# A change to a kernel

A Trainium2 kernel in raw Bass. Each change is traced through the code before it is run; then its result is given, and at the end why.

## The inputs

The reference program's inputs, by name, type and shape:

~~~text
x: float32 [8, 128, 256]
ctx_2048: float32 [8, 128, 256]
L0_attn_Wq: float32 [2048, 256]
L0_attn_Wk: float32 [512, 256]
L0_attn_Wv: float32 [512, 256]
L0_attn_Wo: float32 [256, 2048]
L0_xattn_ssm_kernel: float32 [16, 256]
L0_xattn_D: float32 [16]
L0_ffn_W_gate: float32 [16, 256]
L0_ffn_W_qkv: float32 [768, 256]
~~~

## The kernel

This version passes the check below. Parts that the changes do not touch are left out, as marked.

~~~python
import concourse.bass as bass
from concourse import mybir
from contextlib import ExitStack
FP32 = mybir.dt.float32
BF16 = mybir.dt.bfloat16
FP32R = mybir.dt.float32r
ALU = mybir.AluOpType
ACT = mybir.ActivationFunctionType
AX = mybir.AxisListType
P = 128
NB = 8
D = 256
C = D // P
NG = 4
HG = 4
NH = NG * HG
BQ = 2
NQ = NB // BQ
TOK = BQ * P
NP = 2
UNITS = NQ * NP
STEPS = 4 * UNITS
XH = 16
HD = 8
NPAIR = HD * (HD + 1) // 2
PAIR_AT = [sum(HD - e for e in range(d)) for d in range(HD)]
FH = 16
FD = 16
FB = P // FD
FC = 4
CW = FC * FD
EPS = 1e-5
F_FIRST = 15
SLICE = C * 2 * P
ROPED = ["K", "Q0", "Q1", "Q2", "Q3"]
STAGED = ([("w", 0, i) for i in range(5)] + [("v", 0), ("v", 1)] + [("w", 1, i) for i in range(5)]
          + [("o", i) for i in range(NH // 2)])
STAGE = {piece: n for n, piece in enumerate(STAGED)}
RING = 4
SLOTS = []
for _a in range(STEPS):
    SLOTS.append(("A", _a))
    if _a >= F_FIRST:
        SLOTS.append(("F", _a - F_FIRST))
SLOTS += [("F", f) for f in range(STEPS - F_FIRST, FC * NB)]
NT = len(SLOTS)
AT = {slot: t for t, slot in enumerate(SLOTS)}
DONE_AT = [AT["A", 8 * (b // 2) + 5 + 2 * (b % 2)] + 1 for b in range(NB)]
def place(b):
    w = DONE_AT[b]
    if b < 2:
        return {"X1": (w + 1, 3), "MX": (w + 4, 1), "X2": (w + 4, 3), "GQ": (w + 5, 1), "KV": (w + 5, 2),
                "KT": (w + 6, 2)}
    g = max(w + 6, AT["F", FC * (b - 2) + FC - 1] - 2)
    return {"X1": (w + 2, 1), "MX": (w + 5, 1), "X2": (w + 6, 1), "GQ": (g, 2), "KV": (g, 3), "KT": (g + 2, 1)}
def placed(t, where):
    kind, n = SLOTS[t]
    out = []
    if kind == "A":
        u, k = divmod(n, 4)
        at = {(3, 1): ("K", u + 2), (3, 3): ("Q0", u + 2), (0, 1): ("Q1", u + 1), (0, 3): ("Q2", u + 1),
              (1, 1): ("Q3", u + 1)}.get((k, where))
        if at and at[1] < UNITS:
            out.append(at)
        if u % 2 == 1 and u + 1 < UNITS and (k, where) == (2, 3):
            out.append(("V", u // 2 + 1, 0))
        if u and u % 2 == 0 and (k, where) == (1, 3):
            out.append(("V", u // 2, 1))
        if n < XH // 2:
            out.append(("C", 2 * n + (where > 2), 1 - where % 2))
    for b in range(NB):
        out += [(name, b) for name, at in place(b).items() if at == (t, where)]
    return out
PLACES = (1, 2, 3, 4)
FRONT = ([(name, 0) for name in ROPED] + [("V", 0, 0), ("V", 0, 1), ("K", 1), ("Q0", 1)])
ITEMS = FRONT + [item for t in range(NT) for where in PLACES for item in placed(t, where)]
ITEM = {item: n for n, item in enumerate(ITEMS)}
BANK_OF = [n % 2 if n < len(FRONT) else int(item[0] not in ROPED + ["V", "KV"]) for n, item in enumerate(ITEMS)]
BEFORE = [max([m for m in range(n) if BANK_OF[m] == BANK_OF[n]], default=None) for n in range(len(ITEMS))]
def decoder_kernel(nc, xt_d, x_d, wkq_d, wv_d, wo_d, toep_d, dcoef_d, ctx_d, wf_d, cos_d, sin_d,
                   ident_d, anti_d, causal_d, blocks_d, ties_d, out_d):
    ctx = ExitStack()
    with ctx:
        def sb(name, shape, dt=FP32):
            return ctx.enter_context(nc.sbuf_tensor(name, shape, dt))
        def sem(name):
            return ctx.enter_context(nc.semaphore(name))
        x_raw = sb("x_raw", [P, C, TOK])
        x_hi = sb("x_hi", [P, C, TOK], FP32R)
        x_lo = sb("x_lo", [P, C, TOK], FP32R)
        x = sb("x", [P, NB, D])
        staged = sb("staged", [P, RING, SLICE])
        w_hi = sb("w_hi", [P, NP * 5, C, 2 * P], FP32R)
        w_lo = sb("w_lo", [P, NP * 5, C, 2 * P], FP32R)
        wv_hi = sb("wv_hi", [P, C, NG * P], FP32R)
        wv_lo = sb("wv_lo", [P, C, NG * P], FP32R)
        wo_hi = sb("wo_hi", [P, NH, D], FP32R)
        wo_lo = sb("wo_lo", [P, NH, D], FP32R)
        dcoef = sb("dcoef", [P, XH])
        y36 = sb("y36", [P, NB, C, XH, NPAIR])
        cos = sb("cos", [P, P])
        sin = sb("sin", [P, P])
        ident = sb("ident", [P, P])
        anti = sb("anti", [P, P])
        identb = sb("identb", [P, P], BF16)
        causal = sb("causal", [P, P], BF16)
        blocks = sb("blocks", [P, FC])
        ties = sb("ties", [P, FH])
        q_rope = sb("q_rope", [P, 2, HG, 2 * TOK])
        k_rope = sb("k_rope", [P, 2, 2 * TOK])
        v_tok = sb("v_tok", [P, BQ, NG * P])
        rot = sb("rot", [P, 3, 2 * TOK])
        neg_max = sb("neg_max", [P, 3, HG])
        den = sb("den", [P, 3, HG])
        rden = sb("rden", [P, 3, HG])
        prob = sb("prob", [P, 3, HG * P])
        probT = sb("probT", [P, 2, HG * P])
        head_hi = sb("head_hi", [P, 2, HG * P], FP32R)
        head_lo = sb("head_lo", [P, 2, HG * P], FP32R)
        stats_of = [sb(f"stats{n}", [P, 6]) for n in (1, 2, 3)]
        mean_var_of = [sb(f"mean_var{n}", [P, 2]) for n in (1, 2, 3)]
        var_eps_of = [sb(f"var_eps{n}", [P, 1]) for n in (1, 2, 3)]
        rstd_of = [sb(f"rstd{n}", [P, 1]) for n in (1, 2, 3)]
        half_pow = sb("half_pow", [P, 1])
        kv = sb("kv", [P, 2, C, 2 * NB, NPAIR])
        prod = kv[:, :, :, :, :].rearrange("p n c a k -> p (n c a k)")[:, 0:C * XH * HD * HD].rearrange(
            "p (a j i) -> p a j i", j=HD, i=HD)
        ctxT = sb("ctxT", [P, C, XH * NB, HD])
        wf = ctxT[:, :, :, :].rearrange("p c a i -> p (c a i)")[:, 0:C * (3 * D + FH)].rearrange(
            "p (c n) -> p c n", c=C)
        toep_at = nc.sbuf_base
        toep = sb("toep", [P, 2, 2, D])
        qf = nc.alloc_sbuf_tensor_at("qf", [P, 2, FC, P], FP32R, offset=toep_at)
        scratch = staged[:, :, :].rearrange("p r n -> p (r n)")
        kv_masked = scratch[:, 0:2 * D].rearrange("p (n d h) -> p n d h", n=2, h=FH)
        qmix = scratch[:, 2 * D:4 * D].rearrange("p (r n) -> p r n", r=2)
        mixT = scratch[:, 4 * D:6 * D].rearrange("p (r n) -> p r n", r=2)
        x2T = scratch[:, 6 * D:7 * D]
        krep = scratch[:, 7 * D:7 * D + P].rearrange("p (h d) -> p h d", d=FD)
        ksT = scratch[:, 7 * D + P:8 * D]
        causal_raw = mixT[:, 0, 0:P]
        kblock = sb("kblock", [P, 2, 2, FC, P], FP32R)
        ksT_hi = sb("ksT_hi", [P, P], FP32R)
        ksT_lo = sb("ksT_lo", [P, P], FP32R)
# ... lines 145 to 159 left out
        bank = [ctx.enter_context(nc.psum_tensor(f"bank{i}", [P, 512], FP32)) for i in range(8)]
        ring_bank = [bank[0], bank[1]]
        score_bank = [bank[2], bank[3], bank[7]]
        turn_bank, value_bank, acc_bank = bank[4], bank[5], bank[6]
        in_xt = sem("in_xt")
        in_trig = sem("in_trig")
# ... lines 166 to 230 left out
        def step_of(a):
            u, k = divmod(a, 4)
            return u, k // 2, k % 2
        def ring_of(item):
            return ring_bank[BANK_OF[ITEM[item]]]
        def wait_item(eng, item):
            eng.wait_ge(item_done, ITEM[item] + 1)
        def rope_count(u, name):
            return 5 * u + ROPED.index(name) + 1
        DVE_UNITS = UNITS
        def wait_rope(eng, count):
            if count <= 5 * DVE_UNITS:
                eng.wait_ge(rope_dve_done, count)
            else:
                eng.wait_ge(rope_pool_done, count - 5 * DVE_UNITS)
        def rope_out(u, name):
            if name == "K":
                return k_rope[:, u % 2, :]
            return q_rope[:, u % 2, int(name[1]), :]
        def wait_copied(eng, t):
            kind, n = SLOTS[t]
            if kind == "A":
                eng.wait_ge(copied_a, n + 1)
            else:
                eng.wait_ge(copied_f, n + 1)
        def wait_evicted(eng, t):
            kind, n = SLOTS[t]
            if kind == "A":
                eng.wait_ge(head_lo_done, n + 1)
            else:
                eng.wait_ge(y_copied, n + 1)
        def products(eng, b, distances):
            q = qmix[:, b % 2, :].rearrange("p (a i) -> p a i", i=HD)
            pr = prod[:, :, :, :].rearrange("p a j i -> p a (j i)")
            y = y36[:, b, :, :, :].rearrange("p c h n -> p (c h) n")
            for d in distances:
                at, n = PAIR_AT[d], HD - d
                last = eng.tensor_tensor(pr[:, :, d * HD:d * HD + (n - 1) * (HD + 1) + 1:HD + 1],
                                         y[:, :, at:at + n], q[:, :, 0:n], ALU.mult)
                if d:
                    last = eng.tensor_tensor(pr[:, :, d:d + (n - 1) * (HD + 1) + 1:HD + 1],
                                             y[:, :, at:at + n], q[:, :, d:HD], ALU.mult)
            return last
        NEAR, FAR = range(0, 3), range(3, HD)
        def pairs(eng, a, distances):
            src = ctxT[:, :, 2 * a * NB:(2 * a + 2) * NB, :]
            for d in distances:
                at, n = PAIR_AT[d], HD - d
                last = eng.tensor_tensor(kv[:, a % 2, :, :, at:at + n], src[:, :, :, 0:n], src[:, :, :, d:HD],
                                         ALU.mult)
            return last
        block = ctx.enter_context(nc.Block())
        @block.sync
        def _(sp):
            def load_stage(n):
                if n >= RING:
                    sp.wait_ge(stage_lo_done, n - RING + 1)
                piece = STAGED[n]
                if piece[0] == "w":
                    src = wkq_d[:, 5 * piece[1] + piece[2], :]
                elif piece[0] == "v":
                    src = wv_d[:, piece[1], :]
                else:
                    src = wo_d[:, piece[1], :]
                sp.dma_start(staged[:, n % RING, :], src).then_inc(in_stage[n % RING], 16)
            def load_toep(a):
                if a >= 2:
                    wait_item(sp, ("C", 2 * (a - 2) + 1, 1))
                sp.dma_start(toep[:, a % 2, :, :], toep_d[:, 2 * a:2 * a + 2, :]).then_inc(in_toep[a % 2], 16)
            def load_xt(s):
                if s:
                    sp.wait_ge(x_lo_done, s)
                sp.dma_start(x_raw[:, :, :], xt_d[:, s, :, :]).then_inc(in_xt, 16)
# ... lines 304 to 336 left out
            sp.dma_start(wf[:, :, :], wf_d).then_inc(in_ffn, 16)
            sp.wait_ge(stage_lo_done, len(STAGED))
            sp.dma_start(causal_raw, causal_d).then_inc(in_ffn, 16)
            sp.dma_start(blocks[:, :], blocks_d).then_inc(in_ffn, 16)
# ... lines 341 to 347 left out
        def _(pe):
            def ring_free(item):
                if BEFORE[ITEM[item]] is None:
                    return
                old = ITEMS[BEFORE[ITEM[item]]]
                name, args = old[0], old[1:]
                if name in ROPED:
                    pe.wait_ge(cos_done, rope_count(args[0], name))
                elif name == "V":
                    pe.wait_ge(v_done, 2 * args[0] + args[1] + 1)
                elif name == "C":
                    pe.wait_ge(conv_done, 2 * args[0] + args[1] + 1)
                elif name == "X1":
                    pe.wait_ge(qmix_done, args[0] + 1)
                elif name == "MX":
                    pe.wait_ge(ln2[0], args[0] + 1)
                elif name == "X2":
                    pe.wait_ge(x2copy_done, args[0] + 1)
                elif name == "GQ":
                    pe.wait_ge(qf_lo_done, args[0] + 1)
                elif name == "KV":
                    pe.wait_ge(masked_done, args[0] + 1)
                else:
                    pe.wait_ge(kscopy_done, args[0] + 1)
            def three(out, of_w, of_x, first=False):
                for n in range(3):
                    if first and n == 1:
                        pe.wait_ge(x_lo_done, 1)
                    if first and n == 2:
                        pe.wait_ge(stage_lo_done, 1)
                    for c in range(C):
                        last = pe.matmul(out, of_w(n, c), of_x(n, c), start=(c + n == 0),
                                         stop=(c == C - 1 and n == 2))
                return last
            def project(name, u):
                p, i = u % 2, ROPED.index(name)
                out = ring_of((name, u))
                if u < 2:
                    pe.wait_ge(stage_hi_done, STAGE["w", p, i] + 1)
                    if (u, i) != (0, 0):
                        pe.wait_ge(stage_lo_done, STAGE["w", p, i] + 1)
                if i == 0 and p == 0 and u:
                    pe.wait_ge(x_lo_done, u // 2 + 1)
                for half in range(2):
                    cols = slice(half * P, (half + 1) * P)
                    last = three(out[:, half * TOK:(half + 1) * TOK],
                                 lambda n, c: (w_lo if n == 2 else w_hi)[:, 5 * p + i, c, cols],
                                 lambda n, c: (x_lo if n == 1 else x_hi)[:, c, :],
                                 first=(u == 0 and i == 0 and half == 0))
                last.then_inc(item_done, 1)
            def project_v(s, bi):
                if s == 0 and bi == 0:
                    pe.wait_ge(stage_lo_done, STAGE["v", 1] + 1)
                toks = slice(bi * P, (bi + 1) * P)
                three(ring_of(("V", s, bi))[:, :],
                      lambda n, c: (x_lo if n == 1 else x_hi)[:, c, toks],
                      lambda n, c: (wv_lo if n == 2 else wv_hi)[:, c, :]).then_inc(item_done, 1)
            def conv(head, lb):
                a, hh = head // 2, head % 2
                if hh == 0 and lb == 0:
                    pe.wait_ge(kv_near_done, a + 1)
                    pe.wait_ge(kv_far_done, a + 1)
# ... lines 410 to 417 left out
            def turn_x(name, b, src):
                for c in range(C):
                    last = pe.transpose(ring_of((name, b))[:, c * P:(c + 1) * P], src[:, c * P:(c + 1) * P],
                                        ident[:, :])
                last.then_inc(item_done, 1)
            def gate_query(b):
                out = ring_of(("GQ", b))
                pe.wait_ge(x2copy_done, b + 1)
                if b == 0:
# ... lines 427 to 435 left out
            def kv_project(b):
                for c in range(C):
                    last = pe.matmul(ring_of(("KV", b))[:, :], x2T[:, c * P:(c + 1) * P], wf[:, c, D:3 * D],
                                     start=(c == 0), stop=(c == C - 1))
                last.then_inc(item_done, 1)
            def key_turn(b):
                pe.wait_ge(krep_done, b + 1)
                pe.transpose(ring_of(("KT", b))[:, 0:P], krep[:, :, :].rearrange("p h d -> p (h d)"),
                             ident[:, :]).then_inc(item_done, 1)
            def fill(item):
                name, n = item[0], item[1]
                ring_free(item)
                if name in ROPED:
                    project(name, n)
                elif name == "V":
                    project_v(n, item[2])
                elif name == "C":
                    conv(n, item[2])
                elif name == "X1":
                    pe.wait_ge(ln1[5], n + 1)
                    turn_x("X1", n, x[:, n, :])
                elif name == "MX":
                    pe.wait_ge(mixT_done, n + 1)
                    turn_x("MX", n, mixT[:, n % 2, :])
                elif name == "X2":
                    pe.wait_ge(ln2[5], n + 1)
                    turn_x("X2", n, x[:, n, :])
                elif name == "GQ":
                    gate_query(n)
                elif name == "KV":
                    kv_project(n)
                else:
                    key_turn(n)
            def fills(t, where):
                for item in placed(t, where):
                    fill(item)
            def scores(t):
                kind, n = SLOTS[t]
                out = score_bank[t % 3]
                if t >= 3:
                    pe.wait_ge(exp_done, t - 2)
                if kind == "A":
                    u, bi, gi = step_of(n)
                    wait_rope(pe, rope_count(u, "Q1" if gi == 0 else "Q3"))
                    for h in range(HG):
                        at = (h % 2) * TOK + bi * P
                        last = pe.matmul(out[:, h * P:(h + 1) * P],
                                         q_rope[:, u % 2, 2 * gi + h // 2, at:at + P],
                                         k_rope[:, u % 2, gi * TOK + bi * P:gi * TOK + bi * P + P],
                                         start=True, stop=True)
                else:
                    b, c = divmod(n, FC)
                    if n == 0:
                        pe.wait_ge(mask_done, 1)
# ... lines 490 to 495 left out
                    last = pe.matmul(out[:, :].rearrange("p (h k) -> p h k", k=P), identb[:, :],
                                     causal[:, :].unsqueeze(1).to_broadcast([P, FC, P]),
                                     start=False, stop=True)
                last.then_inc(scores_done, 1)
            def turn(t):
                kind, n = SLOTS[t]
                if kind == "A":
                    pe.wait_ge(norm_done, n + 1)
                else:
                    pe.wait_ge(exp_done, t + 1)
                if t:
                    wait_copied(pe, t - 1)
                for h in range(HG):
                    last = pe.transpose(turn_bank[:, h * P:(h + 1) * P], prob[:, t % 3, h * P:(h + 1) * P],
                                        ident[:, :])
                last.then_inc(turn_done, 1)
            def values(t):
                kind, n = SLOTS[t]
                wait_copied(pe, t)
                if t:
                    wait_evicted(pe, t - 1)
                if kind == "A":
                    u, bi, gi = step_of(n)
                    g = 2 * (u % 2) + gi
                    if u % 2 == 0 and gi == 0:
                        pe.wait_ge(v_done, BQ * (u // 2) + bi + 1)
                    last = pe.matmul(value_bank[:, :], v_tok[:, bi, g * P:(g + 1) * P], probT[:, t % 2, :],
                                     start=True, stop=True)
                else:
                    b, c = divmod(n, FC)
                    if c == 0:
                        pe.wait_ge(vext_done, b + 1)
# ... lines 528 to 532 left out
            def output(a):
                u, bi, gi = step_of(a)
                s, g = u // 2, 2 * (u % 2) + gi
                pe.wait_ge(head_lo_done, a + 1)
                if s == 0 and bi == 0:
                    pe.wait_ge(stage_lo_done, STAGE["o", 2 * g + 1] + 1)
                if gi == 0 and a:
                    pe.wait_ge(acc_done, a // 2)
                for h in range(HG):
                    own = slice(h * P, (h + 1) * P)
                    for n, (hp, wp) in enumerate(((head_hi, wo_hi), (head_hi, wo_lo), (head_lo, wo_hi))):
                        last = pe.matmul(acc_bank[:, 0:D], hp[:, a % 2, own], wp[:, HG * g + h, :],
                                         start=(gi + h + n == 0), stop=(gi == 1 and h == HG - 1 and n == 2))
                last.then_inc(wo_done, 1)
            pe.wait_ge(x_hi_done, 1)
            fill(("K", 0))
            fill(("Q0", 0))
            fill(("Q1", 0))
            fill(("Q2", 0))
            scores(0)
            fill(("Q3", 0))
            fill(("V", 0, 0))
            scores(1)
            fill(("V", 0, 1))
            scores(2)
            fill(("K", 1))
            pe.wait_ge(in_ident, 16)
            turn(0)
            fill(("Q0", 1))
            for t in range(NT):
                if t + 3 < NT:
                    scores(t + 3)
                fills(t, 1)
                if t + 1 < NT:
                    turn(t + 1)
                fills(t, 2)
                values(t)
                fills(t, 3)
                if t and SLOTS[t - 1][0] == "A":
                    output(SLOTS[t - 1][1])
                fills(t, 4)
        @block.scalar
        def _(act):
            for n in range(3):
                act.dma_start(staged[:, n, :], wkq_d[:, n, :]).then_inc(in_stage[n], 16)
            def split_x(s):
                act.wait_ge(in_xt, 16 * s + 16)
                if s:
                    wait_item(act, ("Q3", 2 * s - 1))
                    wait_item(act, ("V", s - 1, 1))
                act.copy(x_hi[:, :, :], x_raw[:, :, :]).then_inc(x_hi_done, 1)
            def split_stage(n):
                piece = STAGED[n]
                src = staged[:, n % RING, :]
                act.wait_ge(in_stage[n % RING], 16 * (n // RING) + 16)
                if piece[0] == "w":
                    dst = w_hi[:, 5 * piece[1] + piece[2], :, :].rearrange("p c n -> p (c n)")
                elif piece[0] == "v":
                    dst = wv_hi[:, piece[1], :]
                else:
                    dst = wo_hi[:, 2 * piece[1]:2 * piece[1] + 2, :].rearrange("p h n -> p (h n)")
                act.copy(dst, src).then_inc(stage_hi_done, 1)
            def rotate(name, u):
                count = rope_count(u, name)
                src = ring_of((name, u))
                wait_item(act, (name, u))
                if count > 3:
                    wait_rope(act, count - 3)
                H2 = P // 2
                own = rot[:, (count - 1) % 3, :]
                act.copy(own[0:H2, :], src[H2:P, :])
                act.copy(own[H2:P, :], src[0:H2, :]).then_inc(rot_done, 1)
            def copy_v(s, bi):
                wait_item(act, ("V", s, bi))
                if s:
                    act.wait_ge(values_done, AT["A", 8 * (s - 1) + 4 + 2 * bi + 1] + 1)
                act.copy(v_tok[:, bi, :], ring_of(("V", s, bi))[:, :]).then_inc(v_done, 1)
            def conv_copy(head, lb):
                wait_item(act, ("C", head, lb))
                act.copy(y36[:, :, lb, head, :],
                         ring_of(("C", head, lb))[:, 0:NB * NPAIR].rearrange("p (b n) -> p b n", b=NB)
                         ).then_inc(conv_done, 1)
            def exps(t):
# ... lines 616 to 618 left out
                for h in range(HG):
                    own = slice(h * P, (h + 1) * P)
                    if SLOTS[t][0] == "A":
                        last = act.activation(prob[:, t % 3, own], score_bank[t % 3][:, own], ACT.Exp,
                                              bias=neg_max[:, t % 3, h:h + 1],
                                              accum_out=den[:, t % 3, h:h + 1])
                    else:
                        last = act.activation(prob[:, t % 3, own], score_bank[t % 3][:, own], ACT.Exp,
                                              bias=neg_max[:, t % 3, h:h + 1])
                last.then_inc(exp_done, 1)
            def copy_prob(t):
                act.wait_ge(turn_done, t + 1)
                if t >= 2:
                    act.wait_ge(values_done, t - 1)
                act.copy(probT[:, t % 2, :], turn_bank[:, :]).then_inc(copied_f, 1)
            def evict_values(t):
                kind, n = SLOTS[t]
                act.wait_ge(values_done, t + 1)
                if kind == "A":
                    if n >= 2:
                        act.wait_ge(wo_done, n - 1)
                    act.copy(head_hi[:, n % 2, :], value_bank[:, :]).then_inc(head_hi_done, 1)
                else:
                    b, c = divmod(n, FC)
                    if c == 0 and b >= 2:
                        act.wait_ge(ynorm_done, b - 1)
                    act.copy(ysum[:, b % 2, FC * c:FC * c + FC, :],
                             value_bank[:, 0:FC * (FD + 1)].rearrange("p (h d) -> p h d", h=FC)
                             ).then_inc(y_copied, 1)
            def mix_query(b):
                wait_item(act, ("X1", b))
                if b == 0:
                    act.wait_ge(stage_lo_done, len(STAGED))
                if b >= 2:
                    act.wait_ge(prod_done, b - 1)
                act.copy(qmix[:, b % 2, :], ring_of(("X1", b))[:, 0:D]).then_inc(qmix_done, 1)
            def x2_copy(b):
                wait_item(act, ("X2", b))
                if b:
                    wait_item(act, ("KV", b - 1))
                act.copy(x2T, ring_of(("X2", b))[:, 0:D]).then_inc(x2copy_done, 1)
            def gate_copy(b):
                wait_item(act, ("GQ", b))
                if b:
                    act.wait_ge(gscore_done, b)
                act.mul(gate[:, :], ring_of(("GQ", b))[:, D:D + FH], -1.0).then_inc(gate_done, 1)
            def query_hi(b):
                if b >= 2:
                    act.wait_ge(scores_done, AT["F", FC * (b - 2) + FC - 1] + 1)
                queries = ring_of(("GQ", b))[:, 0:D].rearrange("p (n t) -> p n t", t=P)
                for r in range(2):
                    own = slice(CW * r, CW * (r + 1))
                    last = act.mul(qf[own, b % 2, r::2, :], queries[own, :, :], FD ** -0.5)
                last.then_inc(qf_hi_done, 1)
            def gate_exp(b):
                act.wait_ge(gneg_done, b + 1)
                if b:
                    act.wait_ge(gprob_done, b)
                act.activation(gexp[:, :], gate[:, :], ACT.Exp, bias=gneg[:, 0:1], scale=-1.0,
                               accum_out=gsum[:, 0:1]).then_inc(gexp_done, 1)
            def key_copy(b):
                wait_item(act, ("KT", b))
                if b:
                    act.wait_ge(kblock_lo_done, b)
                act.copy(ksT, ring_of(("KT", b))[:, 0:P])
                act.copy(ksT_hi[:, :], ring_of(("KT", b))[:, 0:P]).then_inc(kscopy_done, 1)
            def block_keys_hi(b):
                act.wait_ge(kscopy_done, b + 1)
                if b == 0:
                    act.wait_ge(in_ffn, 64)
                if b >= 2:
                    act.wait_ge(scores_done, AT["F", FC * (b - 2) + FC - 1] + 1)
                for c in range(FC):
                    last = act.activation(kblock[:, b % 2, 0, c, :], ksT_hi[:, :].bitcast(FP32), ACT.Copy,
                                          scale=blocks[:, c:c + 1])
                last.then_inc(kblock_hi_done, 1)
            def take(item):
                name, n = item[0], item[1]
                if name in ROPED:
                    rotate(name, n)
                elif name == "V":
                    copy_v(n, item[2])
                elif name == "C":
                    conv_copy(n, item[2])
                elif name == "X1":
                    mix_query(n)
                elif name == "X2":
                    x2_copy(n)
                elif name == "GQ":
                    gate_copy(n)
                    query_hi(n)
                elif name == "KT":
                    key_copy(n)
                    block_keys_hi(n)
            def takes(t, where):
                for item in placed(t, where):
                    take(item)
            split_x(0)
# ... lines 717 to 737 left out
            rotate("Q0", 1)
            for t in range(NT):
                takes(t, 1)
                if t == 0:
                    split_stage(10)
                    split_stage(11)
                if t + 1 < NT and SLOTS[t + 1][0] == "F":
                    copy_prob(t + 1)
                if t + 3 < NT:
                    exps(t + 3)
                takes(t, 2)
                evict_values(t)
                takes(t, 3)
                takes(t, 4)
                for b in range(NB):
                    if t == place(b)["KV"][0]:
                        gate_exp(b)
                if t < 4:
                    split_stage(12 + 2 * t)
                    split_stage(13 + 2 * t)
                for s in range(1, NQ):
                    if t == AT["A", 8 * s - 6]:
                        split_x(s)
        @block.vector
        def _(dve):
            dve.memset(half_pow[:, :], -0.5)
            dve.memset(vext[:, :, FD:FD + 1], 1.0).then_inc(const_set, 1)
            def split_x(s):
                dve.wait_ge(x_hi_done, s + 1)
                dve.tensor_tensor(x_lo[:, :, :], x_raw[:, :, :], x_hi[:, :, :].bitcast(FP32), ALU.subtract
                                  ).then_inc(x_lo_done, 1)
            def split_stage(n):
                piece = STAGED[n]
                src = staged[:, n % RING, :]
                if piece[0] == "w":
                    own = 5 * piece[1] + piece[2]
                    hi, lo = (w[:, own, :, :].rearrange("p c n -> p (c n)") for w in (w_hi, w_lo))
                elif piece[0] == "v":
                    hi, lo = wv_hi[:, piece[1], :], wv_lo[:, piece[1], :]
                else:
                    heads = slice(2 * piece[1], 2 * piece[1] + 2)
                    hi, lo = (w[:, heads, :].rearrange("p h n -> p (h n)") for w in (wo_hi, wo_lo))
                dve.wait_ge(stage_hi_done, n + 1)
                dve.tensor_tensor(lo, src, hi.bitcast(FP32), ALU.subtract).then_inc(stage_lo_done, 1)
            def four(t_ap):
                return t_ap.rearrange("p (b t) -> p b t", t=P)
            def take_cos(name, u):
                count = rope_count(u, name)
                dve.wait_ge(rot_done, count)
                if u >= 2:
                    last = 3 if name == "K" else 2 + int(name[1]) // 2
                    dve.wait_ge(scores_done, AT["A", 4 * (u - 2) + last] + 1)
                dve.tensor_tensor(four(rope_out(u, name)), four(ring_of((name, u))[:, :]),
                                  cos[:, :].unsqueeze(1).to_broadcast([P, 4, P]), ALU.mult
                                  ).then_inc(cos_done, 1)
            def add_sin(name, u):
                count = rope_count(u, name)
                dve.wait_ge(cos_done, count)
                dve.wait_ge(sin_done, count)
                dve.tensor_tensor(rope_out(u, name), rope_out(u, name), rot[:, (count - 1) % 3, :], ALU.add
                                  ).then_inc(rope_dve_done, 1)
            def add_skip(a):
                dve.wait_ge(in_toep[a % 2], 16 * (a // 2) + 16)
                for hh in range(2):
                    last = dve.scalar_tensor_tensor(toep[:, a % 2, hh, 0:P], anti[:, :],
                                                    dcoef[:, 2 * a + hh:2 * a + hh + 1],
                                                    toep[:, a % 2, hh, 0:P], ALU.mult, ALU.add)
                last.then_inc(toep_done, 1)
            def row_max(t):
                dve.wait_ge(scores_done, t + 1)
                dve.tensor_reduce(neg_max[:, t % 3, :],
                                  score_bank[t % 3][:, :].rearrange("p (h k) -> p h k", h=HG),
                                  axis=AX.X, op=ALU.max, negate=True).then_inc(max_done, 1)
            def invert(t):
                dve.wait_ge(exp_done, t + 1)
                dve.reciprocal(rden[:, t % 3, :], den[:, t % 3, :]).then_inc(rden_done, 1)
            def copy_prob(t):
                dve.wait_ge(turn_done, t + 1)
                if t >= 2:
                    dve.wait_ge(values_done, t - 1)
                dve.tensor_copy(probT[:, t % 2, :], turn_bank[:, :]).then_inc(copied_a, 1)
            def head_low(a):
                dve.wait_ge(head_hi_done, a + 1)
                dve.tensor_tensor(head_lo[:, a % 2, :], value_bank[:, :], head_hi[:, a % 2, :].bitcast(FP32),
                                  ALU.subtract).then_inc(head_lo_done, 1)
            def accumulate(a):
                u, bi, gi = step_of(a)
                b = BQ * (u // 2) + bi
                dve.wait_ge(wo_done, a + 1)
                if a == 1:
                    dve.wait_ge(in_x, 16)
                dve.tensor_tensor(x[:, b, :], acc_bank[:, 0:D], x[:, b, :], ALU.add).then_inc(acc_done, 1)
            def first_stats(b):
                dve.wait_ge(acc_done, 4 * (b // BQ) + 3 + b % BQ)
                dve.bn_stats(stats_of[0][:, :], x[:, b, :]).then_inc(ln1[1], 1)
            def pairs_near(a):
                if a >= 2:
                    wait_item(dve, ("C", 2 * (a - 2) + 1, 1))
                pairs(dve, a, range(0, 4)).then_inc(kv_near_done, 1)
            def norm_stats(n, ln, b, src):
                dve.wait_ge(ln[0], b + 1)
                dve.bn_stats(stats_of[n][:, :], src).then_inc(ln[1], 1)
            def norm_aggr(n, ln, b):
                dve.wait_ge(ln[1], b + 1)
                dve.bn_aggr(mean_var_of[n][:, :], stats_of[n][:, :]).then_inc(ln[2], 1)
            def norm_eps(n, ln, b):
                dve.wait_ge(ln[2], b + 1)
                dve.tensor_scalar(var_eps_of[n][:, :], mean_var_of[n][:, 1:2], EPS, None, ALU.add
                                  ).then_inc(ln[3], 1)
            def norm_apply(n, ln, b, src, out):
                dve.wait_ge(ln[4], b + 1)
                dve.tensor_scalar(out, src, mean_var_of[n][:, 0:1], rstd_of[n][:, 0:1],
                                  ALU.subtract, ALU.mult).then_inc(ln[5], 1)
            def mix_sum(b):
                dve.wait_ge(prod_done, b + 1)
                if b >= 2:
                    wait_item(dve, ("MX", b - 2))
                dve.tensor_reduce(mixT[:, b % 2, :], prod[:, :, :, :], axis=AX.X, op=ALU.add
                                  ).then_inc(mixT_done, 1)
            def add_mix(b):
                wait_item(dve, ("MX", b))
                dve.tensor_tensor(x[:, b, :], ring_of(("MX", b))[:, 0:D], x[:, b, :], ALU.add
                                  ).then_inc(ln2[0], 1)
                norm_stats(1, ln2, b, x[:, b, :])
            def query_lo(b):
                dve.wait_ge(qf_hi_done, b + 1)
                queries = ring_of(("GQ", b))[:, 0:D].rearrange("p (n t) -> p n t", t=P)
                for r in range(2):
                    own, other = slice(CW * r, CW * (r + 1)), slice(CW * (1 - r), CW * (2 - r))
                    last = dve.scalar_tensor_tensor(qf[other, b % 2, r::2, :], queries[own, :, :], FD ** -0.5,
                                                    qf[own, b % 2, r::2, :].bitcast(FP32),
                                                    ALU.mult, ALU.subtract)
                last.then_inc(qf_lo_done, 1)
            def gating(b):
# ... lines 872 to 878 left out
                dve.wait_ge(gscore_done, b + 1)
                dve.tensor_reduce(gbest[:, 0:1], gscore[:, :], axis=AX.X, op=ALU.max
                                  ).then_inc(gbest_done, 1)
                dve.wait_ge(gbest_done, b + 1)
                dve.tensor_scalar(chosen[:, :], gscore[:, :], gbest[:, 0:1], None, ALU.is_equal
                                  ).then_inc(chosen_done, 1)
            def masked(b):
                dve.wait_ge(chosen_done, b + 1)
                wait_item(dve, ("KV", b))
                dve.tensor_tensor(kv_masked[:, :, :, :],
                                  ring_of(("KV", b))[:, :].rearrange("p (n d h) -> p n d h", n=2, h=FH),
                                  chosen[:, :].unsqueeze(1).unsqueeze(2).to_broadcast([P, 2, FD, FH]),
                                  ALU.mult).then_inc(masked_done, 1)
            def share(b):
# ... lines 893 to 898 left out
                if b:
                    wait_item(dve, ("KT", b - 1))
                dve.tensor_copy(krep[:, :, :], kv_shared[:, 0, :].unsqueeze(1).to_broadcast([P, FB, FD])
                                ).then_inc(krep_done, 1)
# ... lines 903 to 905 left out
            def y_scale(b):
                dve.wait_ge(y_copied, FC * b + FC)
                dve.reciprocal(yden[:, :], ysum[:, b % 2, :, FD]).then_inc(yden_done, 1)
                dve.wait_ge(yden_done, b + 1)
                dve.tensor_tensor(ynorm[:, :, :], ysum[:, b % 2, :, 0:FD],
                                  yden[:, :].unsqueeze(2).to_broadcast([P, FH, FD]), ALU.mult
                                  ).then_inc(ynorm_done, 1)
            def add_ffn(b):
                dve.wait_ge(ynorm_done, b + 1)
                dve.tensor_tensor(y_flat, y_flat, x[:, b, :], ALU.add).then_inc(ln3[0], 1)
                norm_stats(2, ln3, b, y_flat)
            def take(item):
                name, n = item[0], item[1]
                if name in ROPED:
                    take_cos(name, n)
                elif name == "MX":
                    add_mix(n)
                elif name == "GQ":
                    query_lo(n)
                    gating(n)
                elif name == "KV":
                    masked(n)
            def takes(t, where):
                for item in placed(t, where):
                    take(item)
            def sums(t, where):
                for item in placed(t, where):
                    if item[0] in ROPED and item[1] < DVE_UNITS:
                        add_sin(*item)
            split_x(0)
# ... lines 936 to 957 left out
            add_skip(0)
            split_stage(7)
            invert(0)
            row_max(1)
            split_stage(8)
            invert(1)
            row_max(2)
            take_cos("K", 1)
            copy_prob(0)
            split_stage(9)
            take_cos("Q0", 1)
            add_sin("K", 1)
            add_sin("Q0", 1)
            for t in range(NT):
                kind, n = SLOTS[t]
                ends = [b for b in range(NB) if t == DONE_AT[b] + 1]
                mixes = [b for b in range(NB) if t == place(b)["MX"][0]]
                shares = [b for b in range(NB) if t == place(b)["KV"][0] + 1]
                outs = [b for b in range(NB) if t == AT["F", FC * b + FC - 1] + 1]
                if t + 2 < NT and SLOTS[t + 2][0] == "A":
                    invert(t + 2)
                for a in range(1, STEPS, 2):
                    if t == AT["A", a] + 2:
                        accumulate(a)
                for b in ends:
                    first_stats(b)
                if t + 3 < NT:
                    row_max(t + 3)
                for b in ends:
                    norm_aggr(0, ln1, b)
                for b in shares:
                    share(b)
                for b in ends:
                    norm_eps(0, ln1, b)
                if t + 1 < NT and SLOTS[t + 1][0] == "A":
                    copy_prob(t + 1)
                takes(t, 1)
                if t == 0:
                    split_stage(10)
                    split_stage(11)
                for b in ends:
                    norm_apply(0, ln1, b, x[:, b, :], x[:, b, :])
                for b in mixes:
                    norm_aggr(1, ln2, b)
                takes(t, 2)
                for b in mixes:
                    norm_eps(1, ln2, b)
                sums(t, 1)
                for b in outs:
                    y_scale(b)
                if kind == "A":
                    head_low(n)
                for b in mixes:
                    norm_apply(1, ln2, b, x[:, b, :], x[:, b, :])
                for b in outs:
                    add_ffn(b)
                takes(t, 3)
                for b in outs:
                    norm_aggr(2, ln3, b)
                for b in range(NB):
                    if t == place(b)["MX"][0] - 1:
                        mix_sum(b)
                for b in outs:
                    norm_eps(2, ln3, b)
                if kind == "A" and n + 1 < XH // 2:
                    pairs_near(n + 1)
                    add_skip(n + 1)
                sums(t, 3)
                if t < 4:
                    split_stage(12 + 2 * t)
                    split_stage(13 + 2 * t)
                for s in range(1, NQ):
                    if t == AT["A", 8 * s - 6]:
                        split_x(s)
                if t == AT["A", XH // 2]:
                    dve.wait_ge(in_ffn, 64)
                    dve.wait_ge(in_ident, 16)
                    dve.tensor_copy(causal[:, :], causal_raw)
                    dve.tensor_copy(identb[:, :], ident[:, :]).then_inc(mask_done, 1)
                for b in outs:
                    norm_apply(2, ln3, b, y_flat, x[:, b, :])
            b = NB - 1
            y_scale(b)
            add_ffn(b)
            norm_aggr(2, ln3, b)
            norm_eps(2, ln3, b)
            norm_apply(2, ln3, b, y_flat, x[:, b, :])
        @block.gpsimd
        def _(pool):
            def times_sin(name, u):
                count = rope_count(u, name)
                own = rot[:, (count - 1) % 3, :]
                pool.wait_ge(rot_done, count)
                pool.tensor_tensor(own.rearrange("p (b t) -> p b t", t=P), own.rearrange("p (b t) -> p b t", t=P),
                                   sin[:, :].unsqueeze(1).to_broadcast([P, 4, P]), ALU.mult
                                   ).then_inc(sin_done, 1)
                if u >= DVE_UNITS:
                    pool.wait_ge(cos_done, count)
                    pool.wait_ge(sin_done, count)
                    pool.tensor_tensor(rope_out(u, name), rope_out(u, name), own, ALU.add
                                       ).then_inc(rope_pool_done, 1)
            def pairs_far(a):
                if a >= 2:
                    wait_item(pool, ("C", 2 * (a - 2) + 1, 1))
                pairs(pool, a, range(4, HD)).then_inc(kv_far_done, 1)
            def normalize(t):
                n = SLOTS[t][1]
                pool.wait_ge(rden_done, n + 1)
                own = prob[:, t % 3, :].rearrange("p (h k) -> p h k", h=HG)
                pool.tensor_tensor(own, own, rden[:, t % 3, :].unsqueeze(2).to_broadcast([P, HG, P]),
                                   ALU.mult).then_inc(norm_done, 1)
            def power(n, ln, b):
                pool.wait_ge(ln[3], b + 1)
                pool.tensor_tensor(rstd_of[n][:, :], var_eps_of[n][:, :], half_pow[:, :], ALU.pow
                                   ).then_inc(ln[4], 1)
            def mix_products(b, distances):
                if distances[0] == 0:
                    pool.wait_ge(qmix_done, b + 1)
                    if b == 0:
                        wait_item(pool, ("C", XH - 1, 1))
                        pool.wait_ge(conv_done, 2 * XH)
                    else:
                        pool.wait_ge(mixT_done, b)
                last = products(pool, b, distances)
                if distances[-1] == HD - 1:
                    last.then_inc(prod_done, 1)
            def block_keys_lo(b):
                if b == 0:
                    pool.wait_ge(in_ffn, 64)
                pool.wait_ge(kscopy_done, b + 1)
                pool.tensor_tensor(ksT_lo[:, :], ksT, ksT_hi[:, :].bitcast(FP32), ALU.subtract
                                   ).then_inc(ks_lo_done, 1)
                if b >= 2:
                    pool.wait_ge(scores_done, AT["F", FC * (b - 2) + FC - 1] + 1)
                pool.wait_ge(ks_lo_done, b + 1)
                pool.tensor_tensor(kblock[:, b % 2, 1, :, :],
                                   ksT_lo[:, :].bitcast(FP32).unsqueeze(1).to_broadcast([P, FC, P]),
                                   blocks[:, :].unsqueeze(2).to_broadcast([P, FC, P]), ALU.mult
                                   ).then_inc(kblock_lo_done, 1)
            def takes(t, where):
                for item in placed(t, where):
                    if item[0] in ROPED:
                        times_sin(*item)
            pool.wait_ge(in_trig, 32)
            for name in ROPED:
                times_sin(name, 0)
            pool.wait_ge(in_ctx, 16)
# ... lines 1105 to 1109 left out
            times_sin("Q0", 1)
            for t in range(NT):
                kind, n = SLOTS[t]
                if t + 2 < NT and SLOTS[t + 2][0] == "A":
                    normalize(t + 2)
                for b in range(NB):
                    if t == DONE_AT[b] + 1:
                        power(0, ln1, b)
                takes(t, 1)
                for b in range(NB):
                    if t == place(b)["MX"][0]:
                        power(1, ln2, b)
                takes(t, 3)
                for b in range(NB):
                    if t == AT["F", FC * b + FC - 1] + 1:
                        power(2, ln3, b)
                for b in range(NB):
                    if t == DONE_AT[b] + 2:
                        mix_products(b, NEAR)
                    if t == DONE_AT[b] + 3:
                        mix_products(b, FAR)
                    if t == place(b)["KT"][0]:
                        block_keys_lo(b)
                if kind == "A" and n + 1 < XH // 2:
                    pairs_far(n + 1)
            power(2, ln3, NB - 1)
def _layouts(a):
# ... lines 1137 to 1139 left out
    L = {}
# ... lines 1141 to 1160 left out
    root = float(P) ** -0.25
    sign = np.where(np.arange(P) < P // 2, -1.0, 1.0)[:, None]
    L["cos"] = (np.cos(angle).astype(np.float64) * root).astype(f)
    L["sin"] = (np.sin(angle).astype(np.float64) * root * sign).astype(f)
    L["ident"] = np.eye(P, dtype=f)
    L["anti"] = np.eye(P, dtype=f)[::-1]
    L["causal"] = np.where(np.tril(np.ones((P, P))) > 0, 0.0, -1e30).astype(f)
    L["blocks"] = (np.arange(P)[:, None] % CW // FD == np.arange(FC)[None, :]).astype(f)
    L["ties"] = np.broadcast_to(np.arange(FH, 0, -1).astype(f)[None, :], (P, FH))
    return {k: np.ascontiguousarray(v) for k, v in L.items()}
def kernel(**inputs):
    import concourse.bacc as bacc
# ... lines 1173 to 1176 left out
    for name, a in _layouts(inputs).items():
        arrays[f"in_{name}"] = a
        args.append(nc.dram_tensor(f"in_{name}", a.shape, mybir.dt.from_np(a.dtype),
                                   kind="ExternalInput").ap())
    out = nc.dram_tensor("out", (NB, P, D), FP32, kind="ExternalOutput").ap()
    decoder_kernel(nc, *args, out)
    result = run_bass_kernel_spmd(nc, [arrays], core_ids=[0])
    return result.results[0]["out"]
~~~

## The check

Each version is built for the chip and then run in the instruction-level simulator with its race detector on. The run must end, and the outputs must be finite and agree with the reference within bounds. A version can fail by a data race, a semaphore race, a deadlock, NaN or inf, wrong values, a read of memory that it has not written, or a refusal by the build. The simulator fills memory that was never written with NaN and refuses most reads of bytes that still belong to an earlier tile.

## Change 1, to the kernel above

~~~diff
--- before.py
+++ after.py
@@ -30,7 +30,7 @@
 FC = 4
 CW = FC * FD
 EPS = 1e-5
-F_FIRST = 15
+F_FIRST = 18
 SLICE = C * 2 * P
 ROPED = ["K", "Q0", "Q1", "Q2", "Q3"]
 STAGED = ([("w", 0, i) for i in range(5)] + [("v", 0), ("v", 1)] + [("w", 1, i) for i in range(5)]
@@ -49,10 +49,10 @@
 def place(b):
     w = DONE_AT[b]
     if b < 2:
-        return {"X1": (w + 1, 3), "MX": (w + 4, 1), "X2": (w + 4, 3), "GQ": (w + 5, 1), "KV": (w + 5, 2),
-                "KT": (w + 6, 2)}
-    g = max(w + 6, AT["F", FC * (b - 2) + FC - 1] - 2)
-    return {"X1": (w + 2, 1), "MX": (w + 5, 1), "X2": (w + 6, 1), "GQ": (g, 2), "KV": (g, 3), "KT": (g + 2, 1)}
+        return {"X1": (w + 2, 2), "MX": (w + 5, 1), "X2": (w + 6, 2), "GQ": (w + 6, 4), "KV": (w + 7, 2),
+                "KT": (w + 8, 2)}
+    g = max(w + 9, AT["F", FC * (b - 2) + FC - 1] - 1) if b < NB - 2 else w + 7
+    return {"X1": (w + 2, 1), "MX": (g - 2, 1), "X2": (g - 1, 2), "GQ": (g, 2), "KV": (g + 1, 1), "KT": (g + 2, 2)}
 def placed(t, where):
     kind, n = SLOTS[t]
     out = []
@@ -75,7 +75,26 @@
 FRONT = ([(name, 0) for name in ROPED] + [("V", 0, 0), ("V", 0, 1), ("K", 1), ("Q0", 1)])
 ITEMS = FRONT + [item for t in range(NT) for where in PLACES for item in placed(t, where)]
 ITEM = {item: n for n, item in enumerate(ITEMS)}
-BANK_OF = [n % 2 if n < len(FRONT) else int(item[0] not in ROPED + ["V", "KV"]) for n, item in enumerate(ITEMS)]
+def fill_banks():
+    own, free, clock = [], [0, 0], 0
+    def fill(item):
+        nonlocal clock
+        length, held = {"V": (14, 7), "C": (4, 6), "KV": (9, 9), "GQ": (7, 20)}.get(
+            item[0], (14, 21) if item[0] in ROPED else (3, 6))
+        bank = int(free[1] < free[0])
+        clock = max(clock, free[bank]) + length
+        free[bank] = clock + held
+        own.append(bank)
+    for item in FRONT:
+        fill(item)
+    for t in range(NT):
+        clock += 9
+        for where, length in zip(PLACES, (4, 9, 14 if t and SLOTS[t - 1][0] == "A" else 0, 0)):
+            for item in placed(t, where):
+                fill(item)
+            clock += length
+    return own
+BANK_OF = fill_banks()
 BEFORE = [max([m for m in range(n) if BANK_OF[m] == BANK_OF[n]], default=None) for n in range(len(ITEMS))]
 def decoder_kernel(nc, xt_d, x_d, wkq_d, wv_d, wo_d, toep_d, dcoef_d, ctx_d, wf_d, cos_d, sin_d,
                    ident_d, anti_d, causal_d, blocks_d, ties_d, out_d):
~~~

### Trace

1. The diff, hunk by hunk.
 - `F_FIRST = 18`: alters `SLOTS`, `AT`, `DONE_AT`, `NT`, and so slot-indexed waits (`scores_done`, `exp_done`, `turn_done`, `values_done`).
 - `place(b)`: moves X1, MX, X2, GQ, KV and KT to new (slot, where) pairs. For b < 2, GQ now has where = 4. For b >= 2 the anchor g changes, and MX and X2 hang off g. This touches mixT, x2T, qf, kblock and the ring banks.
 - `fill_banks()` replaces the `BANK_OF` expression. Ring banks 0 and 1 are handed out by a modelled clock; `BEFORE` follows from that.

2. Slot numbers. A0 to A18 sit at t = 0 to 18, F0 at 19, A19 at 20, F1 at 21, A20 at 22, F2 at 23, A21 at 24, F3 at 25. A31 is at 44, F13 at 45, F14 at 46 and F31 at 63, so NT = 64 as before. `DONE_AT` becomes 6, 8, 14, 16, 25, 29, 41, 45.

3. Placements.
 - b=0 (w=6): X1 (8,2), MX (11,1), X2 (12,2), GQ (12,4), KV (13,2), KT (14,2).
 - b=1 (w=8): X1 (10,2), MX (13,1), X2 (14,2), GQ (14,4), KV (15,2), KT (16,2).
 - b=2 (w=14): g = max(23, 25-1) = 24, so X1 (16,1), MX (22,1), X2 (23,2), GQ (24,2), KV (25,1), KT (26,2).
 - b=3 (w=16): g = max(25, 33-1) = 32, MX (30,1).
 - b=7 (w=45): g = 52, GQ (52,2), KT (54,2).

4. Are the keys ready before the F scores? `scores(t + 3)` puts block 0's first F scores (slot 19) at loop trip 16, after KT(0) at 14. Block 2's first (F8, slot 35) goes out at trip 32, after KT at 26. Block 7's (F28, slot 60) goes out at trip 57, after KT at 54. The order of issue on the tensor queue is sound.

5. Does the double buffer of qf hold? `query_hi(b)` waits `scores_done` for `AT["F", FC * (b - 2) + FC - 1] + 1`. For b=7 that is F23 at slot 55, whose scores are issued at the head of trip 52, ahead of GQ(7) at (52,2). For b=2 it is slot 25, issued at trip 22, ahead of trip 24. That wait can be met.

6. Is the bank list aligned with `ITEMS`? `fill_banks` walks FRONT, then t, PLACES and `placed(t, where)`, the same order. For FRONT the model gives banks 0,1,0,1,0,1,0,1,0: after K0 free is [35,0], after Q0 [35,49], after Q1 [70,49], and after V(0,0) both are 105, so V(0,1) takes bank 0. This equals the old `n % 2`. `BEFORE` still names the last item in the same bank, and `ring_free` waits on its consumer.

7. Could two fills of one (t,1) land in one bank, making the second wait on a consumer that sits behind `copy_prob(t + 1)`? After a rope fill the chosen bank's free time is clock + 21. The other bank's is at most the earlier clock + 21, and the clock has since grown by at least 14. So the second fill takes the other bank.

8. Next, which engines visit where = 4? PE does, with `fills(t, 4)`. ScalarE does, with `takes(t, 4)`. The vector loop is printed whole from `for t in range(NT):` to `norm_apply(2, ln3, b, y_flat, x[:, b, :])`. It contains `takes(t, 1)`, `takes(t, 2)` and `takes(t, 3)`, and no call with 4. In the old layout only some C items had where = 4, and the vector `take` does nothing for a C item. Now GQ(0) is at (12,4) and GQ(1) at (14,4).

9. What does the vector engine do for GQ? `elif name == "GQ": query_lo(n); gating(n)`. These are reached only through `takes`, apart from any call in the left-out prologue lines, which precede the loop. For n = 0 and 1 the loop calls neither. `query_lo` holds `last.then_inc(qf_lo_done, 1)`. `gating` holds the increment of `chosen_done` and, in the printed part, the wait on `gscore_done`. Gating is partly left out, but its `chosen_done` increment is printed.

10. Who waits? The vector engine at trip 13, `takes(13, 2)`, meets KV(0), and `masked(0)` starts with `dve.wait_ge(chosen_done, b + 1)`, that is 1. The value is 0, and the next `gating` call is for b = 2 at (24,2), behind this very wait in the same stream. So the vector engine cannot pass trip 13.

11. Does PE even get that far? The item after GQ(0) in its bank runs `pe.wait_ge(qf_lo_done, args[0] + 1)`, that is 1. The fills soon after are Q3 of unit 4 and MX(1) at (13,1), then KV(0) at (13,2). By the reasoning of step 7, the two at (13,1) take different banks, so one of them reuses GQ(0)'s bank. PE then stops at trip 13 on `qf_lo_done`, before `turn(14)`. The vector engine's `copy_prob(14)` in trip 13 would then wait on `turn_done`. Either way both streams stop for ever.

12. A correction to step 11's detail: whichever stream stops first, nothing ahead of it can release it, since `query_lo(0)` exists nowhere in the remaining vector stream. The result does not depend on the bank choice, because step 10 alone blocks.

13. Is there a second cycle further on? `mix_products(3, NEAR)` runs on Pool at t = 18 and waits `mixT_done >= 3`. That is `mix_sum(2)`, placed on the vector engine at MX - 1 = 21. Pool's `normalize(22)` (A20) is at its trip 20, behind that wait. The vector engine's trip 21 has `copy_prob(22)` before `mix_sum(2)`. It needs `turn(22)`, which needs `norm_done >= 21`, and that needs `normalize(22)`. So this is a second closed cycle. In the old layout `mix_sum(2)` fell at trip 18, where only `copy_prob(19)` came first and its normalize was at Pool trip 17.

14. Could anything fail earlier than trip 12? `mix_products(1)` at Pool trip 10 waits for `mix_sum(0)`, also at trip 10. `copy_prob(11)` ahead of it needs `normalize(11)` from Pool trip 9, so that closes. Buffers and shapes are unchanged and no operand is new, so the build has nothing new to refuse. The Trainium skill's hang page gives an unsatisfiable semaphore wait as a usual cause of a hang, which fits here.

15. Weighing. The missing vector visit to where = 4 is certain on every schedule and is met at trip 13. The Pool and vector cycle at trips 18 to 22 is also certain but lies behind it. No race or wrong value is seen before. The forecast is a hang: `chosen_done` and `qf_lo_done` stay at 0 while `masked(0)` and PE wait for 1.

Verdict before the run: it deadlocks (chance of passing: 2 in 100).

### Result

The version deadlocked.

~~~text
DeadlockException: Deadlock detected!
simulate(): machine quiescent with 7 timeline(s) still parked — deadlock:
  Core 0: DVE waits for PE, PE waits for DVE.
  Core 0: DVE is stuck at I-4081 (EventSemaphore, just before kernel.py:837): turn_done (Sem135) is 14 and must be >= 15. PE I-1044 (Matmult, kernel.py:528) would add 1, but comes 7 instructions after I-1036, where PE is stuck; 49 more instructions would add to it.
  Core 0: PE is stuck at I-1036 (EventSemaphore, just before kernel.py:439): qf_lo_done (Sem168) is 0 and must be >= 1. DVE I-4293 (TensorScalarPtr, kernel.py:886) would add 1, but comes 123 instructions after I-4081, where DVE is stuck; 5 more instructions would add to it.
  Core 0: SP is stuck at I-122 (DMACopy, kernel.py:364): ln3_out (Sem161) is 0 and must be >= 1. DVE I-4354 (TensorScalarPtr, kernel.py:868) would add 1, but comes 156 instructions after I-4081, where DVE is stuck; 7 more instructions would add to it.
  Core 0: ACT is stuck at I-2891 (EventSemaphore, just before kernel.py:659): values_done (Sem138) is 13 and must be >= 14. PE I-1050 (Matmult, kernel.py:541) would add 1, but comes 11 instructions after I-1036, where PE is stuck; 50 more instructions would add to it.
  Core 0: PL is stuck at I-4998 (TensorTensor, kernel.py:1090): ln2_eps (Sem153) is 1 and must be >= 2. DVE I-4096 (TensorScalarPtr, kernel.py:864) would add 1, but comes 9 instructions after I-4081, where DVE is stuck; 6 more instructions would add to it.
~~~

## Trying a fix

Step 11 found it: `qf_lo_done` at 0 stops PE before `turn(14)`, so `turn_done` stays 14 and DVE waits for 15 in trip 13. Step 8 names the missing visit. Step 13's cycle behind it recurs for blocks 4 and 5, so `mix_sum` moves as well.

~~~diff
--- before.py
+++ after.py
@@ -1032,8 +1032,9 @@
                     add_ffn(b)
                 takes(t, 3)
+                takes(t, 4)
                 for b in outs:
                     norm_aggr(2, ln3, b)
                 for b in range(NB):
-                    if t == place(b)["MX"][0] - 1:
+                    if t == DONE_AT[b] + 4:
                         mix_sum(b)
                 for b in outs:
~~~

`takes(t, 4)` reaches GQ(0) and GQ(1) in trips 12 and 14, before KV. `mix_sum` falls at trips 10, 12, 18, 20, 29, 33, 45 and 49, one or more trips after Pool's FAR products and before MX. Each `mixT` half is freed by MX(b-2), placed earlier. Blocks 2 to 5 now hold `mixT` longer, under existing waits. The main risk is in left-out waits in `gating` and `share`. Chance of passing: 85 in 100.

The patched version passed the check.

The run confirms that both edits together pass; it proves neither hunk alone, and the patched version was not run on a chip. The patch cures the fault: blocks 0 and 1 now get `query_lo` and `gating`. It keeps change 1's placements and gives up only the tie of `mix_sum` to MX, holding `mixT` longer for blocks 2 to 5. Later trips for `mix_products` are another, untested place for the second hunk.

## Why change 1 failed

The rule comes from the code: every (slot, where) given to an item must be visited by each engine that serves it through `fills` or `takes`. A step such as Pool's `block_keys_lo`, which is called by the slot alone, needs no visit to the where. The same vector loop was safe before because GQ stood at where 1 or 2, and the items at where 4 were C items, which DVE ignores. A chip would hang too: the Trainium skill's hang page lists unsatisfiable semaphore waits as a cause.

The trace in hindsight. The forecast of a hang was right. Steps 8, 9 and 11 decided it.

Step 10, "meets KV(0)", is false as the place of the stop: DVE parks earlier in trip 13, in `copy_prob(14)`. Step 11 already allowed this. Step 15, "while `masked(0)` and PE wait for 1", repeats the error; `masked(0)` is not reached. Step 1 wrongly lists `NT` among the values that `F_FIRST` alters: it stays 64, as step 2 says. Step 15's "trips 18 to 22" takes slot 22 for a trip: the trips in step 13's cycle run from 18 to 21.

The message settles step 9's doubt about the left-out prologue: DVE's I-4293 and "5 more instructions" are six increments of `qf_lo_done`, one for each of blocks 2 to 7.

Step 13's second cycle recounts correctly, but no run showed it. The patched version lacks it, since `mix_sum(2)` moves to trip 18.

To carry over. When a schedule table moves an item to a new position, check that every engine that serves the item by its position visits that position in its loop. Recheck also any step whose trip is computed from the moved entry, such as `mix_sum`, against the waits ahead of it.
